# A change to a kernel

A Trainium2 kernel in raw Bass. Each change is traced through the code before it is run; then its result is given, and at the end why.

## The inputs

From the reference program:

~~~python
kernel_name = 'mk_gps_d1_gnn_r8_9fde68'
~~~

The reference program's inputs, by name, type and shape:

~~~text
x: float32 [6250, 256]
src: int32 [200000]
dst: int32 [200000]
edge_weight: float32 [200000]
L0_mix_W_qk: float32 [2, 256, 256]
L0_mix_b_qk: float32 [2, 256]
L0_mix_W_v: float32 [256, 256]
L0_mix_b_v: float32 [256]
L0_mix_gamma: float32 [256]
L0_mix_beta: float32 [256]
L0_ffn_router_w: float32 [8, 256]
L0_ffn_w1: float32 [8, 256, 256]
L0_ffn_b1: float32 [8, 256]
L0_ffn_w2: float32 [8, 256, 256]
L0_ffn_b2: float32 [8, 256]
~~~

## The kernel

This version passes the check below. Parts that the changes do not touch are left out, as marked.

~~~python
from contextlib import ExitStack
import concourse.bass as bass
from concourse import mybir
import numpy as np
F32 = mybir.dt.float32
BF16 = mybir.dt.bfloat16
I32 = mybir.dt.int32
U32 = mybir.dt.uint32
ALU = mybir.AluOpType
ACT = mybir.ActivationFunctionType
AX = mybir.AxisListType
P = 128
N = 6250
D = 256
KC = D // P
E = 200000
NEXP = 8
NXT = (2 * N + NEXP * (P - 1)) // P
EPS = 1e-5
GT = 4
GROUP = GT * P
NG = N // GROUP
TAIL = N - NG * GROUP
NT = NG * GT + 1
NB = NT
NQ = 7
GN, DN = 3, 4
CB = GN + DN
NCH = NQ * CB
REAL = (35, 35, 34, 30, 30, 30, 30)
LP, SP2 = 18, 15
HP = LP // 2
COLS = GN * 2 * LP + DN * 2 * SP2
# ... lines 34 to 45 left out
class Stage:
# ... lines 47 to 53 left out
    def sb(self, name, shape, dt=F32):
        return self.ctx.enter_context(self.nc.sbuf_tensor(f"{self.name}_{name}", shape, dt))
    def ps(self, name, shape, dt=F32):
        return self.ctx.enter_context(self.nc.psum_tensor(f"{self.name}_{name}", shape, dt))
    def sem(self, name):
        return self.ctx.enter_context(self.nc.semaphore(f"{self.name}_{name}"))
def wait_then_pass(eng, sem, value, passed):
    if isinstance(value, int):
        if value > 0:
            eng.wait_ge(sem, value)
        return
    eng.wait_ge(sem, value)
# ... lines 66 to 74 left out
class Bins:
    NV = 5
    NE = DN + GN + 1
    HALVES = 2 * CB
    HOTS = CB + sum(r % 2 for r in REAL)
# ... lines 80 to 89 stand in the diff
    KEEP_AT = BIN_AT + 4
    ROWS_AT = KEEP_AT + 4 * (GN - 1) + 1
    LAST_AT = KEEP_AT + 4 * (CB - 1)
    assert LAST_AT < NB
    LINKS = 1 + LP + 2 + 2 + 1 + CB + 1
    def __init__(self, nc, st, above, iota49, iota128, ident, low_i):
        self.nc, self.above, self.iota49, self.iota128, self.ident, self.low_i = nc, above, iota49, iota128, ident, low_i
        NV, NE = self.NV, self.NE
# ... lines 98 to 111 left out
        self.onehot = st.sb("onehot", [P, LP, CB, NB, 2], BF16)
        RH = st.sb("RH", [P, 2 * HP * NV * NB * 2], BF16)
        self.R = RH[:, :].rearrange("p (j t v b h) -> p j t v b h", j=2, t=HP, v=NV, b=NB)
# ... lines 115 to 121 stand in the diff
        self.SL = SL[:, :].rearrange("p (j t s h) -> p j t s h", j=2, t=HP, s=P)
        self.spare = SL[:, :].bitcast(F32)
# ... lines 124 to 133 stand in the diff
        self.src_i = BH[:, 0:2 * ET].bitcast(I32)
        self.dst_i = BH[:, 2 * ET:4 * ET].bitcast(I32)
# ... lines 136 to 141 stand in the diff
        self.w_left = st.sem("w_left")
        self.pe_c = st.sem("pe_c")
# ... lines 144 to 153 left out
        self.low_ready = st.sem("low_ready")
        self.weighted_done = st.sem("weighted_done")
        self.links, self.count = 0, 0
# ... lines 157 to 160 left out
        self.mm = self.base[0]
# ... lines 162 to 173 left out
    def of_pairs(a, q, k, first, to):
        at = q * COLS + (k * 2 * LP if k < GN else GN * 2 * LP + (k - GN) * 2 * SP2) + 2 * first
        return a[:, at:at + 2 * (to - first)].rearrange("p (t a h) -> p t a h", a=1, h=2)\
            .to_broadcast([P, to - first, NB, 2])
# ... lines 178 to 183 stand in the diff
            self.nc.scalar.copy(self.w1b[:, :], self.ew).then_inc(self.w_cast, 1)
        else:
            act.wait_ge(self.w_left, n)
            self.nc.scalar.copy((self.w2b, self.w3b)[n - 1][:, :], self.rest).then_inc(self.w_cast, 1)
# ... lines 188 to 195 left out
    def link(self, dve, ins):
        self.count += 1
        ins.then_inc(self.c, 1)
        dve.wait_ge(self.c, self.count)
    def dve_consts(self, dve):
# ... lines 201 to 207 stand in the diff
        self.link(dve, last)
# ... lines 209 to 229 left out
    def pe_bounds(self, pe):
# ... lines 231 to 233 left out
        nc.tensor.transpose(self.mm[0:NCH, P:2 * P], self.cmax[:, :], self.ident[:, :]).then_inc(self.pe_c, 1)
    def dve_bounds(self, dve):
        nc = self.nc
        dve.wait_ge(self.pe_c, 1)
# ... lines 238 to 244 left out
    def pe_spread(self, pe):
        pe.wait_ge(self.c, self.BOUNDED)
        self.nc.tensor.matmul(self.mm[:, 0:NCH], self.ones_f[:, :], self.diag[:, :], start=True, stop=True)\
            .then_inc(self.pe_c, 1)
    def dve_relate(self, dve):
        nc = self.nc
        assert self.count == self.BOUNDED, self.count
        dve.wait_ge(self.pe_c, 2)
        nc.vector.tensor_copy(self.low_i[:, :], self.mm[0:1, 0:NCH]).then_inc(self.low_ready, 1)
# ... lines 254 to 263 left out
    def pe_share(self, pe, q, n):
# ... lines 265 to 280 left out
        if 0 <= s < self.HALVES:
            k, part_ = divmod(s, 2)
            a, b = self.half(k, part_)
            if late == 0:
                pe.wait_ge(self.half_made, q * self.HALVES + s + 1)
                if part_ == 0:
                    if q * CB + k >= 2:
                        pe.wait_ge(self.kept, q * CB + k - 1)
# ... lines 289 to 304 left out
    def next_link(self, dve, q, ins):
        self.links += 1
        ins.then_inc(self.chain, 1)
        dve.wait_ge(self.chain, q * self.LINKS + self.links)
    def dve_share(self, dve, q, n):
        nc, onehot, before = self.nc, self.onehot, self.before
# ... lines 311 to 330 left out
        if self.CHAIN_AT <= n < self.BASE_AT:
            for t in range((n - self.CHAIN_AT) * self.LINKS_A_STEP, min((n - self.CHAIN_AT + 1) * self.LINKS_A_STEP, LP)):
                w = CB if t < SP2 else GN
                self.next_link(dve, q, nc.vector.tensor_tensor(before[:, t + 1, 0:w, :, :], before[:, t, 0:w, :, :],
# ... lines 335 to 341 stand in the diff
                                            self.base[i][:, 0:CB * NB])
            self.next_link(dve, q, ins)
            for a, b, end in ((0, GN, LP), (GN, CB, SP2)):
                ins = nc.vector.tensor_tensor(self.total[:, a:b, :], before[:, end, a:b, :, 1],
# ... lines 346 to 350 left out
        if self.SLOT_AT <= n < self.HALF_AT:
            late, part_ = divmod(n - self.SLOT_AT, 2)
            cut = SP2 // 2
            for a, b, w in ((0, cut, CB),) if part_ == 0 else ((cut, SP2, CB), (SP2, LP, GN)):
# ... lines 355 to 360 left out
                ins = nc.vector.tensor_tensor(piece, piece, other, op)
# ... lines 362 to 384 left out
        if n == self.ROWS_AT:
            dve.wait_ge(self.kept, q * CB + GN)
            if q > 0:
                dve.wait_ge(self.rows_taken, q)
            lows = self.lowb[:, q * CB:q * CB + GN].rearrange("p (a c) -> p a c", a=1)
# ... lines 390 to 403 stand in the diff
ROWS = [[P] * GT] * NG + [[TAIL]]
def norm_stage(nc, x, W_k, b_k, src_t, dst_t, ew_t, xn_dram, xnT_dram, keyT, gmax, ident, bins):
# ... lines 406 to 408 left out
    with Stage(nc, "ln") as st:
# ... lines 410 to 423 left out
        keyed = st.sem("keyed")
# ... lines 425 to 438 left out
        evacuated = st.sem("evacuated")
# ... lines 440 to 446 stand in the diff
                def load(g):
# ... lines 448 to 470 left out
            def _(pool):
                pool.dma_start(wk[:, :, :], W_k.rearrange("(c p) e -> p c e", p=P)).then_inc(w_in, 16)
                with nc.allow_non_contiguous_dma(reason="one column per feature block"):
                    pool.dma_start(bk[:, :], b_k.rearrange("(c p) -> p c", p=P)).then_inc(w_in, 16)
                bins.pool_parts(pool)
            @block.vector
            def _(dve):
# ... lines 478 to 615 left out
def mix_stage(nc, x, W_q, b_q, W_v, b_v, gamma, beta, xn_dram, xnT_dram, h, keyT, gmax, ident, bins):
    PB = 3
    U = 2 * NG + 1
    with Stage(nc, "mix") as st:
# ... lines 620 to 660 left out
        pe_c = st.sem("pe_c")
# ... lines 662 to 668 left out
        W_LOADS = 6
# ... lines 670 to 676 stand in the diff
        xnT_view = xnT_dram.rearrange("(c p) n -> p c n", p=P)
        def tiles_of(u):
            return ROWS[u // 2][2 * (u % 2):2 * (u % 2) + 2]
        with nc.Block() as block:
            @block.sync
            def _(sp):
                def load_xn(g):
# ... lines 684 to 687 left out
                    sp.dma_start(dst, node_view(xn_dram, g, ROWS[g])).then_inc(xn_in[g % 2], 16)
# ... lines 689 to 694 left out
                        sp.dma_start(dst[:, :], src.rearrange("(c p) -> p c", p=P)).then_inc(w_in, 16)
# ... lines 696 to 701 stand in the diff
                    w, r = sum(ROWS[g]), ROWS[g][0]
# ... lines 703 to 710 left out
            def _(pe):
                bins.pe_bounds(pe)
                def turn(u):
# ... lines 714 to 717 left out
                    for i, r in enumerate(tiles_of(u)):
                        at = (2 * (u % 2) + i) * P
# ... lines 720 to 827 left out
            def _(pool):
                pool.wait_ge(exped, NG + 1)
                pool.wait_ge(c, FINAL)
                for g in range(NG + 1):
                    n, r = len(ROWS[g]), ROWS[g][0]
                    pool.wait_ge(xq_done, g + 1)
                    if n == GT:
                        out, a, b = h[:, g * GT:(g + 1) * GT, :], xg[:, g % 2, :, :], \
                            qbias[:, :].rearrange("p (a d) -> p a d", a=1).to_broadcast([P, GT, D])
                    else:
                        out, a, b = h[:r, g * GT, :], xg[:r, g % 2, 0, :], qbias[:r, :]
                    nc.gpsimd.tensor_tensor(out, a, b, ALU.add).then_inc(h_done, 1)
            @block.vector
            def _(dve):
# ... lines 842 to 863 left out
                def link(ins):
                    links[0] += 1
                    ins.then_inc(c, 1)
                    dve.wait_ge(c, links[0])
# ... lines 868 to 907 left out
                dve.wait_ge(pe_c, 3)
# ... lines 909 to 926 left out
def edge_stage(nc, xn_dram, sum_dram, low_i, flag, h, ident, iota128, bins, router_w, rwT, logits, hn_dram):
    with Stage(nc, "edge") as st:
        NE, AHEAD = bins.NE, 5
        recb, recd, scale = bins.recb, bins.recd, bins.scale
        most1 = st.sb("most1", [P, 1])
        row_i = st.sb("row_i", [P, 2, NB * GN], I32)
# ... lines 933 to 946 stand in the diff
        hnb = bins.spare[:, 0:HB * D].rearrange("p (j d) -> p j d", j=HB)
        at = HB * D
        hnT = bins.spare[:, at:at + 2 * D].rearrange("p (j k r) -> p j k r", j=2, k=KC)
# ... lines 950 to 955 left out
        at += 2 * HB
        std, rstd = (bins.spare[:, at + i * HB:at + (i + 1) * HB] for i in range(2))
        at += 2 * HB
# ... lines 959 to 965 stand in the diff
        c = st.sem("c")
        hot_done = st.sem("hot_done")
        weighted_done = bins.weighted_done
        gathered = [st.sem(f"gathered{j}") for j in range(AHEAD)]
        a_done = st.sem("a_done")
        a_kept = st.sem("a_kept")
        stepped = st.sem("stepped")
        summed = st.sem("summed")
# ... lines 974 to 988 left out
        with nc.Block() as block:
            @block.sync
            def _(sp):
# ... lines 992 to 1000 stand in the diff
                    sp.dma_start(node_view(sum_dram, g, ROWS[g]), src).then_inc(h_saved[g % 4], 16)
                load_windows(1)
                for q in range(2, NQ):
                    sp.wait_ge(stepped, (q - 1) * NB)
                    load_windows(q)
                sp.wait_ge(bins.half_binned, NQ * bins.HALVES)
# ... lines 1007 to 1014 left out
            def _(pool):
                for q in range(NQ):
                    pool.wait_ge(bins.rows_ready, q + 1)
                    nc.gpsimd.tensor_copy(row_i[:, q % 2, :], bins.next_rows[:, :, :].rearrange("p b c -> p (b c)"))\
                        .then_inc(bins.rows_taken, 1)
                    pool.wait_ge(bins.rows_taken, q + 1)
                    for b in range(NB):
                        t = q * NB + b
                        if t >= AHEAD:
                            pool.wait_ge(stepped, t - AHEAD + 1)
                        for i in range(GN):
                            pool.indirect_dma_start(
                                out=G[:, t % AHEAD, i, :], out_offset=None, in_=xn_dram,
                                in_offset=bass.IndirectOffsetOnAxis(ap=row_i[:, q % 2, b * GN + i:b * GN + i + 1],
                                                                    axis=0)).then_inc(gathered[t % AHEAD], 16)
            @block.tensor
            def _(pe):
# ... lines 1032 to 1046 left out
                def route(b):
                    if b == 2:
                        pe.wait_ge(bins.decoded, NQ)
                        pe.wait_ge(rw_in, 16)
                        for k in range(KC):
                            last = nc.tensor.transpose(tp[0][:, k * NEXP:(k + 1) * NEXP], rws[:, k * P:(k + 1) * P],
                                                       ident[0:NEXP, 0:NEXP])
                        last.then_inc(rw_turned, 1)
                    if b == 5:
                        pe.wait_ge(rw_out, 1)
                    if 0 <= b - 5 < NT:
                        turn(b - 5)
                    if 0 <= b - 7 < NT:
                        score(b - 7)
                def products(q, b):
                    t = q * NB + b
# ... lines 1063 to 1086 stand in the diff
                    pe.wait_ge(win_in[q % 2], (q // 2 + 1) * 16 * DN)
                    for b in range(NB):
                        products(q, b)
                        if q + 1 == NQ and b == 0:
                            pe.wait_ge(flag_in, 1)
                            nc.tensor.transpose(mm[0:1, 0:P], most1[:, :], ident[:, :])
                            nc.tensor.transpose(mm[0:1, P:P + NCH], bins.span[:, :], ident[0:NCH, 0:NCH]).then_inc(bounds, 1)
# ... lines 1094 to 1096 left out
            def _(act):
                def keep(q, b):
                    t = q * NB + b
                    j = t % 2
# ... lines 1101 to 1107 stand in the diff
                    if t >= 2:
# ... lines 1109 to 1115 stand in the diff
                    act.wait_ge(var_done, 2 * t + 2)
                    if t >= HB:
# ... lines 1118 to 1127 left out
                def route(b):
                    if b == 2:
                        act.wait_ge(rw_turned, 1)
                        nc.scalar.copy(rwT[:, :, :].rearrange("p c e -> p (c e)"), tp[0][:, 0:KC * NEXP]).then_inc(rw_out, 1)
                    if 0 <= b - 3 < NT:
                        root(b - 3)
                    if 0 <= b - 6 < NT:
                        turn_out(b - 6)
# ... lines 1136 to 1150 left out
            def _(dve):
                def one_hots(q, b):
                    t = q * NB + b
                    if t >= 2:
                        dve.wait_ge(a_done, t - 1)
                        dve.wait_ge(weighted_done, t - 1)
# ... lines 1157 to 1168 stand in the diff
                    if q == 0 and b % GT == 0:
# ... lines 1170 to 1176 stand in the diff
                    nc.vector.bn_stats(stats[0:r, t % 2, :], h[0:r, t, :]).then_inc(var_done, 1)
                    dve.wait_ge(var_done, 2 * t + 1)
                    nc.vector.bn_aggr(mv[0:r, t % HB, :], stats[0:r, t % 2, :]).then_inc(var_done, 1)
                def normalise(t):
# ... lines 1181 to 1187 left out
                    nc.vector.tensor_scalar(hnb[0:r, t % HB, :], h[0:r, t, :], mv[0:r, t % HB, 0:1],
                                            rstd[0:r, t % HB:t % HB + 1], ALU.subtract, ALU.mult).then_inc(hn_done, 1)
                    dve.wait_ge(hn_done, t + 1)
                    nc.vector.tensor_tensor(h[0:r, t, :], h[0:r, t, :], hnb[0:r, t % HB, :], ALU.add).then_inc(h_done, 1)
                def route(b):
                    if b == 0:
# ... lines 1194 to 1199 stand in the diff
                        normalise(b - 4)
                one_hots(0, 0)
                for q in range(NQ):
# ... lines 1203 to 1244 stand in the diff
        dst_i = st.sb("dst_i", [P, ET], I32)
# ... lines 1246 to 1286 left out
        passed = {e: st.sem(f"passed_{e}") for e in ("sp", "pool", "pe", "dve")}
# ... lines 1288 to 1375 left out
                        def link(ins):
                            k[0] += 1
                            ins.then_inc(c, 1)
                            wait_then_pass(dve, c, t * STEP + k[0], passed["dve"])
# ... lines 1380 to 1406 left out
                        def link(ins):
                            k[0] += 1
                            ins.then_inc(normed, 1)
                            wait_then_pass(dve, normed, t * NORM + k[0], passed["dve"])
# ... lines 1411 to 1427 left out
def ffn_stage(nc, logits, w1, b1, w2, b2, h, ident, above, iota8, iota128, hn_dram, ys_dram, b2p_dram, out):
    with Stage(nc, "ffn") as st:
# ... lines 1430 to 1433 left out
        order = st.sb("order", [P, NXT])
        number = st.sb("number", [P, NT])
# ... lines 1436 to 1447 left out
def route_block(nc, logits, share, place, expert, order, number, b1, w2, b2, b1T, w2s, b2e, b2p, wx_in, bias_in, b2p_dram,
                above, iota8, iota128,
                ident):
    NE = NT * NEXP
    with Stage(nc, "route") as st:
# ... lines 1453 to 1457 left out
        total = st.sb("total", [P, NT])
# ... lines 1459 to 1468 left out
        rank = st.sb("rank", [P, NT, NEXP])
        n_i = st.sb("n_i", [P, NEXP], I32)
        tiles = st.sb("tiles", [P, NEXP])
        tend = st.sb("tend", [P, NEXP])
        first = st.sb("first", [P, NEXP])
# ... lines 1474 to 1484 stand in the diff
        ones_f = st.sb("ones_f", [P, P])
        b2q = st.sb("b2q", [NEXP, 3, D], BF16)
# ... lines 1487 to 1492 stand in the diff
        act_c = st.sem("act_c")
        pool_c = st.sem("pool_c")
        pe_c = st.sem("pe_c")
        def over_e(a):
# ... lines 1497 to 1503 stand in the diff
            def _(act):
                act.wait_ge(c, SHIFTED)
                nc.scalar.activation(prob[:, :, :], prob[:, :, :], ACT.Exp).then_inc(act_c, 1)
                act.wait_ge(wx_in, 64)
                nc.scalar.copy(b2q[:, 0, :], b2e[:, :]).then_inc(act_c, 1)
                for k in range(2):
                    act.wait_ge(pool_c, NUMBERED + k + 1)
                    nc.scalar.copy(b2q[:, k + 1, :], b2r[:, k, :]).then_inc(act_c, 1)
            @block.sync
            def _(sp):
                sp.dma_start(b2e[:, :], b2).then_inc(wx_in, 16)
                sp.dma_start(w2s[:, :, :, :], w2.rearrange("e (c p) f -> p e c f", p=P)).then_inc(wx_in, 16)
                with nc.allow_non_contiguous_dma(reason="one column per hidden block and expert"):
                    for k in range(KC):
                        sp.dma_start(b1T[:, k, :], b1[:, k * P:(k + 1) * P].rearrange("e p -> p e")).then_inc(wx_in, 16)
                sp.wait_ge(act_c, EXPED + 3)
                sp.dma_start(b2p_dram.rearrange("k (e f) -> e k f", f=D), b2q[:, :, :]).then_inc(bias_in, 16)
                sp.wait_ge(bias_in, 16)
                sp.dma_start(b2p[:, :, :].rearrange("k e f -> k (e f)"), b2p_dram).then_inc(bias_in, 16)
            @block.gpsimd
            def _(pool):
                pool.iota(number_i[:, :], [[P, NT]], base=0, channel_multiplier=1).then_inc(pool_c, 1)
                for k in range(2):
                    pool.wait_ge(act_c, EXPED + k + 1)
                    if k:
                        pool.wait_ge(pool_c, NUMBERED + 1)
                    nc.gpsimd.tensor_tensor(b2r[:, k, :], b2r[:, 0, :] if k else b2e[:, :], b2q[:, k, :],
                                            ALU.subtract).then_inc(pool_c, 1)
                pool.wait_ge(c, COUNTED)
                pool.affine_select(out=cnt[:, :, :], in_=cnt[:, :, :], compare_op=ALU.is_ge, fill=0.0, base=N - 1,
                                   pattern=[[-P, NT], [0, NEXP]], channel_multiplier=-1).then_inc(pool_c, 1)
            @block.tensor
            def _(pe):
                pe.wait_ge(c, CAST)
# ... lines 1538 to 1543 stand in the diff
            @block.vector
            def _(dve):
                v = nc.vector
                n = [0]
                def link(ins):
                    n[0] += 1
                    ins.then_inc(c, 1)
                    dve.wait_ge(c, n[0])
# ... lines 1552 to 1582 left out
                dve.wait_ge(pe_c, 1)
# ... lines 1584 to 1590 left out
                link(v.tensor_scalar_add(n_i[:, :], cum[:, NT - 1, :], float(P - 1)))
                link(v.tensor_single_scalar(n_i[:, :], n_i[:, :], 7, op=ALU.arith_shift_right))
                link(v.tensor_copy(tiles[:, :], n_i[:, :]))
# ... lines 1594 to 1625 stand in the diff
    T2 = (NT + 1) // 2
    PIECES = [(k, a, b) for k in range(2) for a, b in ((0, T2 // 2), (T2 // 2, T2))]
    with Stage(nc, "list") as st:
        own = st.sb("own", [P, 2])
# ... lines 1630 to 1639 left out
        at = st.sb("at", [P, 2, T2, NXT, 2], BF16)
        value = st.sb("value", [P, 2, T2, 2, NXT, 2], BF16)
        rows = st.sb("rows", [P, 2, T2, P, 2], BF16)
# ... lines 1643 to 1654 stand in the diff
                                                value[:r, k, t // 2, :, :, t % 2].rearrange("p v c -> p (v c)"),
                                                start=n == 0 and t == 0, stop=n == len(PIECES) - 1 and t == NT - 1)
                last.then_inc(summed, 1)
            @block.vector
            def _(dve):
                v = nc.vector
                n = [0]
                def link(ins):
                    n[0] += 1
                    ins.then_inc(c, 1)
                    dve.wait_ge(c, n[0])
# ... lines 1666 to 1679 left out
                def over_pairs(x, a, b):
                    return x[:, :, :].rearrange("p (a c) h -> p a c h", a=1).to_broadcast([P, b - a, x.shape[1], 2])
                for k, a, b in PIECES:
# ... lines 1683 to 1689 stand in the diff
                link(v.tensor_copy(low[:, :], listed[:, NXT:2 * NXT]))
                link(v.scalar_tensor_tensor(found[:, :], listed[:, 0:NXT], float(2 * P), low[:, :], ALU.mult, ALU.add))
# ... lines 1692 to 1695 left out
def expert_block(nc, hn_dram, ys_dram, w1, b1T, w2s, b2p, wx_in, bias_in, token, target, expert, share, number, iota128, h,
                 out, ident):
    AHEAD = 7
# ... lines 1699 to 1703 left out
    with Stage(nc, "exp") as st:
# ... lines 1705 to 1727 left out
        pe_c = st.sem("pe_c")
# ... lines 1729 to 1738 left out
        passed = {e: st.sem(f"passed_{e}") for e in ("sp",)}
        both = ys_dram.rearrange("(n k) d -> n (k d)", k=2)
# ... lines 1741 to 1873 left out
                def link(ins):
                    n[0] += 1
                    ins.then_inc(c, 1)
                    dve.wait_ge(c, n[0])
# ... lines 1878 to 1915 left out
    xn_dram = nc.dram_tensor("xn_scratch", [N, D], F32).ap()
# ... lines 1917 to 1921 left out
        ident = st.sb("ident", [P, P])
# ... lines 1923 to 1926 left out
        iota128 = st.sb("iota128", [P, P])
        iota49 = st.sb("iota49", [P, NB], BF16)
        iota_i = st.sb("iota_i", [P, P], I32)
        flag = st.sb("flag", [1, 1], I32)
        low_i = st.sb("low_i", [1, NCH], I32)
# ... lines 1932 to 1967 left out
    columns, at = [], 0
# ... lines 1969 to 1971 left out
        spare = np.repeat(tiles[at + k - 1:at + k], wide - k, axis=0)
# ... lines 1973 to 1996 left out
~~~

## The check

Each version is built for the chip and then run in the instruction-level simulator with its race detector on. The run must end, and the outputs must be finite and agree with the reference within bounds. A version can fail by a data race, a semaphore race, a deadlock, NaN or inf, wrong values, a read of memory that it has not written, or a refusal by the build. The simulator fills memory that was never written with NaN and refuses most reads of bytes that still belong to an earlier tile.

## Change 1, to the kernel above

~~~diff
--- before.py
+++ after.py
@@ -80,10 +80,11 @@
     HOT_AT = 0
     HOT_STEPS = 4
     CHAIN_AT = HOT_AT + HOT_STEPS
-    LINKS_A_STEP = 5
+    LINKS_A_STEP = 4
     CHAIN_STEPS = -(-LP // LINKS_A_STEP)
     BASE_AT = CHAIN_AT + CHAIN_STEPS
-    SLOT_AT = BASE_AT + 1
+    START_AT = BASE_AT + 1
+    SLOT_AT = START_AT + 1
     SLOT_STEPS = 4
     HALF_AT = SLOT_AT + SLOT_STEPS
     BIN_AT = HALF_AT + 2
@@ -115,7 +116,7 @@
         BH = st.sb("BH", [P, (LP + 1) * CB * NB * 2], BF16)
         self.before = BH[:, :].rearrange("p (t c b h) -> p t c b h", t=LP + 1, c=CB, b=NB)
         self.start = st.sb("start", [P, CB, NB, 2], BF16)
-        self.total = st.sb("total", [P, CB, NB], BF16)
+        self.total = RH[:, 0:CB * NB].rearrange("p (c b) -> p c b", c=CB)
         self.slot = st.sb("slot", [P, LP, CB, 2], BF16)
         self.most = st.sb("most", [P, NQ])
         SL = st.sb("SL", [P, 2 * HP * P * 2], BF16)
@@ -124,10 +125,10 @@
         self.raw = st.sb("raw", [P, CB, NV, NB])
         self.ones_f = self.raw[0:NCH, 0, :, :].rearrange("p v b -> p (v b)")[:, 0:P]
         self.diag = self.raw[0:NCH, 0, :, :].rearrange("p v b -> p (v b)")[:, P:P + NCH]
-        self.recb = st.sb("recb", [P, NB, NE], BF16)
-        self.recd = st.sb("recd", [P, NB, DN])
-        self.scale = st.sb("scale", [P, NB, CB])
-        self.part = st.sb("part", [P, CB, NB])
+        self.recb = st.sb("recb", [P, 2, NB, NE], BF16)
+        self.recd = st.sb("recd", [P, 2, NB, DN], BF16)
+        self.scale = st.sb("scale", [P, 2, NB, CB])
+        self.part = self.spare[:, 0:CB * NB].rearrange("p (k b) -> p k b", k=CB)
         self.next_rows = st.sb("next_rows", [P, NB, GN], I32)
         self.iota128b = st.sb("iota128b", [P, P, 2], BF16)
         self.iota49b = st.sb("iota49b", [P, NB, 2], BF16)
@@ -136,6 +137,8 @@
         self.ew = RH[:, 0:2 * ET].bitcast(F32)
         self.rest = RH[:, 2 * ET:4 * ET].bitcast(F32)
         self.dst_f = SL[:, 0:2 * ET].bitcast(F32)
+        self.win0 = st.sb("win0", [P, DN, D])
+        self.win_in = [st.sem(f"win_in{j}") for j in range(2)]
         self.e_in = st.sem("e_in")
         self.c = st.sem("c")
         self.w_cast = st.sem("w_cast")
@@ -178,6 +181,11 @@
     def sp_load(self, sp, src_t, dst_t, ew_t):
         for d, x in ((self.src_i, src_t), (self.dst_i, dst_t), (self.ew, ew_t)):
             sp.dma_start(d, x).then_inc(self.e_in, 16)
+    def sp_windows(self, sp, xn_dram):
+        sp.wait_ge(self.low_ready, 1)
+        for i in range(DN):
+            first = sp.value_load(self.low_i[0:1, GN + i:GN + i + 1], min_val=0, max_val=N - P)
+            sp.dma_start(self.win0[:, i, :], xn_dram[bass.ds(first, P), :]).then_inc(self.win_in[0], 16)
     def act_parts(self, act, n):
         if n == 0:
             act.wait_ge(self.e_in, 48)
@@ -201,7 +209,7 @@
         nc = self.nc
         nc.vector.memset(self.ones[:, :], 1.0)
         nc.vector.memset(self.ones_f[:, :], 1.0)
-        nc.vector.memset(self.recb[:, :, self.NE - 1:self.NE], 0.0)
+        nc.vector.memset(self.recb[:, :, :, self.NE - 1:self.NE], 0.0)
         for i in range(2):
             nc.vector.tensor_copy(self.iota128b[:, :, i], self.iota128[:, :])
             last = nc.vector.tensor_copy(self.iota49b[:, :, i], self.iota49[:, :])
@@ -335,7 +343,7 @@
                                                                onehot[:, t, 0:w, :, :], ALU.add))
             if n == self.BASE_AT - 1:
                 dve.sem_inc(self.counted, 1)
-        if n == self.SLOT_AT:
+        if n == self.START_AT:
             dve.wait_ge(self.based, q + 1)
             for i in range(2):
                 ins = nc.vector.tensor_copy(self.start[:, :, :, i].rearrange("p c b -> p (c b)"),
@@ -390,14 +398,14 @@
             nc.vector.tensor_tensor(self.next_rows[:, :, :], self.raw[:, 0:GN, 1, :].rearrange("p k b -> p b k"),
                                     lows.to_broadcast([P, NB, GN]), ALU.add).then_inc(self.rows_ready, 1)
     def dve_decode(self, dve, q):
-        nc, raw = self.nc, self.raw
+        nc, raw, d = self.nc, self.raw, q % 2
         dve.wait_ge(self.kept, (q + 1) * CB)
-        if q > 0:
-            dve.wait_ge(self.weighted_done, q * NB)
+        if q > 1:
+            dve.wait_ge(self.weighted_done, (q - 1) * NB)
         self.next_link(dve, q, nc.vector.tensor_tensor(self.part[:, :, :], raw[:, :, 2, :], raw[:, :, 3, :], ALU.add))
-        nc.vector.tensor_copy(self.recb[:, :, 0:CB], raw[:, :, 0, :].rearrange("p k b -> p b k"))
-        nc.vector.tensor_copy(self.recd[:, :, :], raw[:, GN:CB, 1, :].rearrange("p k b -> p b k"))
-        nc.vector.tensor_tensor(self.scale[:, :, :], self.part[:, :, :].rearrange("p k b -> p b k"),
+        nc.vector.tensor_copy(self.recb[:, d, :, 0:CB], raw[:, :, 0, :].rearrange("p k b -> p b k"))
+        nc.vector.tensor_copy(self.recd[:, d, :, :], raw[:, GN:CB, 1, :].rearrange("p k b -> p b k"))
+        nc.vector.tensor_tensor(self.scale[:, d, :, :], self.part[:, :, :].rearrange("p k b -> p b k"),
                                 raw[:, :, 4, :].rearrange("p k b -> p b k"), ALU.add).then_inc(self.decoded, 1)
         dve.wait_ge(self.decoded, q + 1)
         assert self.links == self.LINKS, self.links
@@ -440,7 +448,7 @@
         xnT_view = xnT_dram.rearrange("(c p) n -> p c n", p=P)
         PIECES = {3: [("list", 0), ("list", 1)], 4: [("list", 2), ("list", 3)], 5: [("list", 4)], 6: [("bin", 0)],
                   7: [("bin", 1)], 8: [("bin", 2)], 9: [("bin", 3)], 10: [("bin", 4)], 11: [("bin", 5)],
-                  12: [("bin", 6), ("bin", 7)]}
+                  12: [("bin", 6), ("bin", 7), ("bin", 8)]}
         with nc.Block() as block:
             @block.sync
             def _(sp):
@@ -670,7 +678,7 @@
         SUMS, FINAL = 4, 14
         FIRST = Bins.BASE_AT
         order = list(range(FIRST, NB))
-        IN_SUMS = {u: [order.pop(0) for _ in range(2 if u in (5, 10, 15) else 1)] for u in range(U)}
+        IN_SUMS = {u: [order.pop(0) for _ in range(2 if u in (2, 5, 10, 15) else 1)] for u in range(U)}
         IN_CHAIN = [[order.pop(0) for _ in range(k)] for k in (1, 2, 1, 2)]
         IN_MIX = {g: order[g:g + 1] for g in range(NG + 1)}
         assert sorted(sum(IN_SUMS.values(), []) + sum(IN_CHAIN, []) + sum(IN_MIX.values(), [])) == list(range(FIRST, NB))
@@ -696,6 +704,7 @@
                 sp.dma_start(bv[:, :], b_v.rearrange("(a e) -> a e", a=1)).then_inc(w_in, 16)
                 for g in range(2, NG + 1):
                     load_xn(g)
+                bins.sp_windows(sp, xn_dram)
                 sp.wait_ge(p_turned, U)
                 sp.wait_ge(p_used, U)
                 for g in range(NG + 1):
@@ -933,14 +942,15 @@
         row = st.sb("row", [1, 3])
         bad = st.sb("bad", [1, 3])
         bad1 = st.sb("bad1", [1, 1])
-        win = st.sb("win", [P, 2 * DN, D])
+        win = [bins.win0, st.sb("win1", [P, DN, D])]
         hots = st.sb("hots", [P, 2, NE // 2, P, 2], BF16)
         row_hots = st.sb("row_hots", [P, 2, DN, P])
         weighted = st.sb("weighted", [P, 2, CB, P])
         A = st.sb("A", [P, 2, DN, P])
         G = st.sb("G", [P, AHEAD, GN, D])
-        ap = [st.ps(f"ap{j}", [P, DN * P]) for j in range(2)]
-        op = [st.ps(f"op{j}", [P, D]) for j in range(2)]
+        OB = 3
+        ap = st.ps("ap", [P, DN * P])
+        op = [st.ps(f"op{j}", [P, D]) for j in range(OB)]
         mm = bins.mm
         LASTQ = NQ - 1
         HB = 4
@@ -959,7 +969,7 @@
         eps = bins.spare[:, at:at + 1]
         tp = bins.bp_all
         scores = bins.base[1][:, 0:NT * NEXP].rearrange("p (t e) -> p t e", e=NEXP)
-        win_in = [st.sem(f"win_in{j}") for j in range(2)]
+        win_in = bins.win_in
         h_saved = [st.sem(f"h_saved{j}") for j in range(4)]
         flag_in = st.sem("flag_in")
         bounds = st.sem("bounds")
@@ -992,9 +1002,10 @@
                 def load_windows(q):
                     for i in range(DN):
                         first = sp.value_load(low_i[0:1, q * CB + GN + i:q * CB + GN + i + 1], min_val=0, max_val=N - P)
-                        sp.dma_start(win[:, q % 2 * DN + i, :], xn_dram[bass.ds(first, P), :]).then_inc(win_in[q % 2], 16)
-                load_windows(0)
+                        sp.dma_start(win[q % 2][:, i, :], xn_dram[bass.ds(first, P), :]).then_inc(win_in[q % 2], 16)
                 for g in range(NG + 1):
+                    if g >= 3:
+                        sp.wait_ge(stepped, (g - 2) * GT)
                     if g >= 4:
                         sp.wait_ge(h_saved[g % 4], 16 * (g // 4))
                     src = h[:, g * GT:(g + 1) * GT, :] if g < NG else h[0:TAIL, g * GT, :]
@@ -1063,24 +1074,24 @@
                     j = t % 2
                     rb = t % AHEAD
                     pe.wait_ge(weighted_done, t + 1)
-                    if t >= 2:
-                        pe.wait_ge(a_kept, t - 1)
+                    if t >= 1:
+                        pe.wait_ge(a_kept, t)
                     for i in range(DN):
-                        last = nc.tensor.matmul(ap[j][:, i * P:(i + 1) * P], row_hots[:, j, i, :],
+                        last = nc.tensor.matmul(ap[:, i * P:(i + 1) * P], row_hots[:, j, i, :],
                                                 weighted[:, j, GN + i, :], start=True, stop=True)
                     last.then_inc(a_done, 1)
                     if q + 1 < NQ:
                         bins.pe_share(pe, q + 1, b)
                     else:
                         route(b)
-                    if t >= 2:
-                        pe.wait_ge(summed, t - 1)
+                    if t >= OB:
+                        pe.wait_ge(summed, t - OB + 1)
                     pe.wait_ge(gathered[rb], (t // AHEAD + 1) * 16 * GN)
                     for i in range(GN):
-                        nc.tensor.matmul(op[j][:, :], weighted[:, j, i, :], G[:, rb, i, :], start=i == 0, stop=False)
+                        nc.tensor.matmul(op[t % OB][:, :], weighted[:, j, i, :], G[:, rb, i, :], start=i == 0, stop=False)
                     pe.wait_ge(a_kept, t + 1)
                     for i in range(DN):
-                        last = nc.tensor.matmul(op[j][:, :], A[:, j, i, :], win[:, q % 2 * DN + i, :], start=False,
+                        last = nc.tensor.matmul(op[t % OB][:, :], A[:, j, i, :], win[q % 2][:, i, :], start=False,
                                                 stop=i == DN - 1)
                     last.then_inc(stepped, 1)
                 for q in range(NQ):
@@ -1101,7 +1112,7 @@
                     act.wait_ge(a_done, t + 1)
                     if t >= 2:
                         act.wait_ge(stepped, t - 1)
-                    nc.scalar.copy(A[:, j, :, :].rearrange("p c s -> p (c s)"), ap[j][:, :]).then_inc(a_kept, 1)
+                    nc.scalar.copy(A[:, j, :, :].rearrange("p c s -> p (c s)"), ap[:, :]).then_inc(a_kept, 1)
                 def weigh(q, b):
                     t = q * NB + b
                     act.wait_ge(hot_done, t + 1)
@@ -1109,7 +1120,7 @@
                         act.wait_ge(stepped, t - 1)
                     for i in (*range(GN, CB), *range(GN)):
                         last = nc.scalar.activation(weighted[:, t % 2, i, :], hots[:, t % 2, i // 2, :, i % 2], ACT.Copy,
-                                                    scale=scale[:, b, i:i + 1])
+                                                    scale=scale[:, q % 2, b, i:i + 1])
                     last.then_inc(weighted_done, 1)
                 def root(t):
                     r = rows_of(t)
@@ -1157,12 +1168,12 @@
                     nc.vector.tensor_tensor(
                         hots[:, t % 2, :, :, :],
                         bins.iota128b[:, :, :].rearrange("p (a s) h -> p a s h", a=1).to_broadcast([P, NE // 2, P, 2]),
-                        recb[:, b, :].rearrange("p (t a h) -> p t a h", a=1, h=2).to_broadcast([P, NE // 2, P, 2]),
+                        recb[:, q % 2, b, :].rearrange("p (t a h) -> p t a h", a=1, h=2).to_broadcast([P, NE // 2, P, 2]),
                         ALU.is_equal)
                     nc.vector.tensor_tensor(
                         row_hots[:, t % 2, :, :],
                         iota128[:, :].rearrange("p (a s) -> p a s", a=1).to_broadcast([P, DN, P]),
-                        recd[:, b, :].rearrange("p (c a) -> p c a", a=1).to_broadcast([P, DN, P]),
+                        recd[:, q % 2, b, :].rearrange("p (c a) -> p c a", a=1).to_broadcast([P, DN, P]),
                         ALU.is_equal).then_inc(hot_done, 1)
                 def finish(q, b):
                     dve.wait_ge(stepped, q * NB + b + 1)
@@ -1170,7 +1181,23 @@
                         g = b // GT
                         dve.wait_ge(h_saved[g % 4], 16 * (g // 4 + 1))
                     r = TAIL if b == NB - 1 else P
-                    nc.vector.tensor_tensor(h[:r, b, :], h[:r, b, :], op[(q * NB + b) % 2][:r, :], ALU.add).then_inc(summed, 1)
+                    nc.vector.tensor_tensor(h[:r, b, :], h[:r, b, :], op[(q * NB + b) % OB][:r, :], ALU.add).then_inc(summed, 1)
+                def flag_chain():
+                    dve.wait_ge(bounds, 1)
+                    links = [0]
+                    def link(ins):
+                        links[0] += 1
+                        ins.then_inc(c, 1)
+                        dve.wait_ge(c, links[0])
+                    spans = mm[0:1, P:P + NCH].rearrange("p (q k) -> p q k", q=NQ)
+                    nc.vector.tensor_reduce(bad[:, 0:1], mm[0:1, 0:P], AX.X, ALU.max)
+                    nc.vector.tensor_reduce(bad[:, 1:2], spans[:, :, GN:CB], AX.XY, ALU.max)
+                    link(nc.vector.tensor_reduce(bad[:, 2:3], spans[:, :, 0:GN], AX.XY, ALU.max))
+                    nc.vector.tensor_single_scalar(row[:, 0:1], bad[:, 0:1], float(P), op=ALU.is_gt)
+                    nc.vector.tensor_single_scalar(row[:, 1:2], bad[:, 1:2], float(P), op=ALU.is_ge)
+                    link(nc.vector.tensor_single_scalar(row[:, 2:3], bad[:, 2:3], float(2 * P), op=ALU.is_ge))
+                    link(nc.vector.tensor_reduce(bad1[:, :], row[:, 0:3], AX.X, ALU.max))
+                    link(nc.vector.tensor_copy(flag[:, :], bad1[:, :]))
                 def measure(t):
                     r = rows_of(t)
                     dve.wait_ge(summed, LASTQ * NB + t + 1)
@@ -1194,6 +1221,8 @@
                         dve.wait_ge(bins.half_binned, NQ * bins.HALVES)
                         nc.vector.memset(logits[:, :, :], 0.0)
                         nc.vector.memset(eps, EPS)
+                    if b == 8:
+                        flag_chain()
                     if 0 <= b - 2 < NT:
                         measure(b - 2)
                     if 0 <= b - 4 < NT:
@@ -1203,42 +1232,29 @@
                     for b in range(NB):
                         if b + 1 < NB:
                             one_hots(q, b + 1)
+                        elif q + 1 < NQ:
+                            one_hots(q + 1, 0)
                         if b >= 2:
                             finish(q, b - 2)
+                        elif q > 0:
+                            finish(q - 1, NB - 2 + b)
                         if q + 1 < NQ:
                             bins.dve_share(dve, q + 1, b)
+                            if b == NB - 2:
+                                bins.dve_decode(dve, q + 1)
+                                if q + 2 == NQ:
+                                    nc.vector.tensor_reduce(most1[:, :], bins.most[:, :], AX.X, ALU.max).then_inc(flag_in, 1)
                         else:
                             route(b)
-                    if q + 1 < NQ:
-                        bins.dve_decode(dve, q + 1)
-                        one_hots(q + 1, 0)
-                        if q + 2 == NQ:
-                            nc.vector.tensor_reduce(most1[:, :], bins.most[:, :], AX.X, ALU.max).then_inc(flag_in, 1)
-                    finish(q, NB - 2)
-                    if q + 1 == NQ:
-                        route(NB)
-                    finish(q, NB - 1)
+                finish(LASTQ, NB - 2)
+                route(NB)
+                finish(LASTQ, NB - 1)
                 for b in range(NB + 1, NB + 4):
                     route(b)
                 dve.wait_ge(h_done, NT)
                 dve.wait_ge(scored, NT)
                 nc.vector.tensor_copy(logits[:, 0:NT - 1, :], scores[:, 0:NT - 1, :])
                 nc.vector.tensor_copy(logits[0:TAIL, NT - 1, :], scores[0:TAIL, NT - 1, :])
-                dve.wait_ge(bounds, 1)
-                links = [0]
-                def link(ins):
-                    links[0] += 1
-                    ins.then_inc(c, 1)
-                    dve.wait_ge(c, links[0])
-                spans = mm[0:1, P:P + NCH].rearrange("p (q k) -> p q k", q=NQ)
-                nc.vector.tensor_reduce(bad[:, 0:1], mm[0:1, 0:P], AX.X, ALU.max)
-                nc.vector.tensor_reduce(bad[:, 1:2], spans[:, :, GN:CB], AX.XY, ALU.max)
-                link(nc.vector.tensor_reduce(bad[:, 2:3], spans[:, :, 0:GN], AX.XY, ALU.max))
-                nc.vector.tensor_single_scalar(row[:, 0:1], bad[:, 0:1], float(P), op=ALU.is_gt)
-                nc.vector.tensor_single_scalar(row[:, 1:2], bad[:, 1:2], float(P), op=ALU.is_ge)
-                link(nc.vector.tensor_single_scalar(row[:, 2:3], bad[:, 2:3], float(2 * P), op=ALU.is_ge))
-                link(nc.vector.tensor_reduce(bad1[:, :], row[:, 0:3], AX.X, ALU.max))
-                link(nc.vector.tensor_copy(flag[:, :], bad1[:, :]))
 def any_edges_stage(nc, src_t, dst_t, ew_t, xn_dram, sum_dram, hn_dram, flag, h, rwT, logits, ident, below):
     with Stage(nc, "any") as st:
         src_i = st.sb("src_i", [P, ET], I32)
@@ -1474,11 +1490,10 @@
         pos = st.sb("pos", [P, NT])
         number_i = st.sb("number_i", [P, NT], I32)
         weight = st.sb("weight", [P, NEXP])
-        ge = st.sb("ge", [P, NEXP - 1, NXT])
-        key = st.sb("key", [P, NXT])
+        ge = st.sb("ge", [P, NEXP - 1])
+        gw = st.sb("gw", [P, NEXP - 1])
         part = st.sb("part", [P, NXT])
         own = st.sb("own", [P, 1])
-        own_i = st.sb("own_i", [P, 1], I32)
         own_e = st.sb("own_e", [P, 1])
         at = st.sb("at", [P, 1])
         put = st.sb("put", [P, 2, NXT])
@@ -1487,6 +1502,7 @@
         b2r = st.sb("b2r", [NEXP, 2, D])
         ordered = st.ps("ordered", [P, NXT])
         owned = st.ps("owned", [1, NXT])
+        keyed = st.ps("keyed", [P, NXT])
         pre = st.ps("pre", [P, NE])
         tot = st.ps("tot", [P, NE])
         c = st.sem("c")
@@ -1497,7 +1513,7 @@
             return a[:, :].rearrange("p (t a) -> p t a", a=1).to_broadcast([P, NT, NEXP])
         def over_t(a):
             return a[:, :].rearrange("p (a e) -> p a e", a=1).to_broadcast([P, NT, NEXP])
-        SHIFTED, COUNTED, CAST, PLACED = 3, 18, 19, 40
+        SHIFTED, COUNTED, CAST, KEYED, PLACED = 3, 18, 19, 35, 40
         NUMBERED, SELECTED, EXPED = 1, 4, 1
         with nc.Block() as block:
             @block.scalar
@@ -1538,6 +1554,8 @@
                 flat = cntb[:, :, :].rearrange("p t e -> p (t e)")
                 nc.tensor.matmul(pre[:, :], above[:, :], flat, start=True, stop=True)
                 nc.tensor.matmul(tot[:, :], onesb[:, :], flat, start=True, stop=True).then_inc(pe_c, 1)
+                pe.wait_ge(c, KEYED)
+                nc.tensor.matmul(keyed[:, :], ones_f[:, :], part[:, :], start=True, stop=True).then_inc(pe_c, 1)
                 pe.wait_ge(c, PLACED)
                 nc.tensor.matmul(ordered[:, :], ones_f[0:NXT, :], put[0:NXT, 0, :], start=True, stop=True)
                 nc.tensor.matmul(owned[:, :], ones_f[0:NXT, 0:1], put[0:NXT, 1, :], start=True, stop=True).then_inc(pe_c, 1)
@@ -1594,32 +1612,26 @@
                 link(v.tensor_tensor_scan(tend[:, :], ones[:, 0:NEXP], tiles[:, :], 0.0, ALU.mult, ALU.add))
                 link(v.tensor_tensor(first[:, :], tend[:, :], tiles[:, :], ALU.subtract))
                 v.tensor_scalar(weight[:, :], tiles[:, :], -float(NEXP), 1.0, ALU.mult, ALU.add)
-                link(v.tensor_tensor(ge[:, :, :],
-                                     iota128[:, 0:NXT].rearrange("p (a c) -> p a c", a=1).to_broadcast([P, NEXP - 1, NXT]),
-                                     tend[:, 0:NEXP - 1].rearrange("p (e a) -> p e a", a=1)
-                                     .to_broadcast([P, NEXP - 1, NXT]), ALU.is_ge))
-                link(v.tensor_tensor(ge[:, :, :], ge[:, :, :],
-                                     weight[:, 0:NEXP - 1].rearrange("p (e a) -> p e a", a=1)
-                                     .to_broadcast([P, NEXP - 1, NXT]), ALU.mult))
-                link(v.tensor_reduce(part[:, :], ge[:, :, :].rearrange("p e c -> p c e"), AX.X, ALU.add))
-                link(v.scalar_tensor_tensor(key[:, :], iota128[:, 0:NXT], float(NEXP), part[:, :], ALU.mult, ALU.add))
-                link(v.tensor_tensor(part[:, :], key[:, :], ident[:, 0:NXT], ALU.mult))
-                link(v.tensor_reduce(own[:, :], part[:, :], AX.X, ALU.add))
-                v.tensor_copy(own_i[:, :], own[:, :])
-                link(v.tensor_scalar(part[:, :], key[:, :], own[:, 0:1], None, ALU.is_lt))
-                v.tensor_reduce(at[:, :], part[:, :], AX.X, ALU.add)
-                link(v.tensor_single_scalar(own_i[:, :], own_i[:, :], NEXP - 1, op=ALU.bitwise_and))
-                link(v.tensor_copy(own_e[:, :], own_i[:, :]))
+                link(v.tensor_scalar(ge[:, :], tend[:, 0:NEXP - 1], number[:, 0:1], None, ALU.is_le))
+                link(v.tensor_tensor(gw[:, :], ge[:, :], weight[:, 0:NEXP - 1], ALU.mult))
+                v.tensor_reduce(own_e[:, :], ge[:, :], AX.X, ALU.add)
+                link(v.tensor_reduce(own[:, :], gw[:, :], AX.X, ALU.add))
+                link(v.scalar_tensor_tensor(own[:, :], number[:, 0:1], float(NEXP), own[:, :], ALU.mult, ALU.add))
+                link(v.tensor_scalar(part[:, :], ident[:, 0:NXT], own[:, 0:1], None, ALU.mult))
+                assert n[0] == KEYED, n
+                link(v.tensor_scalar_mul(first[:, :], first[:, :], float(P)))
+                link(v.tensor_tensor(rank[:, :, :], rank[:, :, :], over_t(first), ALU.add))
+                dve.wait_ge(pe_c, 2)
+                link(v.tensor_scalar(part[:, :], keyed[:, :], own[:, 0:1], None, ALU.is_lt))
+                link(v.tensor_reduce(at[:, :], part[:, :], AX.X, ALU.add))
                 v.tensor_scalar(put[:, 0, :], iota128[:, 0:NXT], at[:, 0:1], number[:, 0:1], ALU.is_equal, ALU.mult)
                 link(v.tensor_scalar(put[:, 1, :], iota128[:, 0:NXT], at[:, 0:1], own_e[:, 0:1], ALU.is_equal, ALU.mult))
                 assert n[0] == PLACED, n
-                link(v.tensor_scalar_mul(first[:, :], first[:, :], float(P)))
-                link(v.tensor_tensor(rank[:, :, :], rank[:, :, :], over_t(first), ALU.add))
                 for k in range(2):
                     link(v.tensor_tensor(eq[:, :, :], oh[k][:, :, :], rank[:, :, :], ALU.mult))
                     link(v.tensor_reduce(pos[:, :], eq[:, :, :], AX.X, ALU.add))
                     link(v.tensor_copy(place[:, k, :], pos[:, :]))
-                dve.wait_ge(pe_c, 2)
+                dve.wait_ge(pe_c, 3)
                 link(v.tensor_copy(order[:, :], ordered[:, :]))
                 link(v.tensor_copy(expert[:, :], owned[:, :]))
 def list_block(nc, place, token, target, order, number, iota128):
@@ -1643,12 +1655,21 @@
         listed = st.ps("listed", [P, 2 * NXT])
         c = st.sem("c")
         made = st.sem("made")
+        scaled = st.sem("scaled")
         summed = st.sem("summed")
+        AT = 4
         with nc.Block() as block:
+            @block.scalar
+            def _(act):
+                for n, (k, a, b) in enumerate(PIECES):
+                    act.wait_ge(c, AT + n + 1)
+                    nc.scalar.activation(value[:, k, a:b, 1, :, :], at[:, k, a:b, :, :], ACT.Copy, scale=own[:, k:k + 1])\
+                        .then_inc(scaled, 1)
             @block.tensor
             def _(pe):
                 for n, (k, a, b) in enumerate(PIECES):
                     pe.wait_ge(made, n + 1)
+                    pe.wait_ge(scaled, n + 1)
                     for t in range(2 * a, min(2 * b, NT)):
                         r = TAIL if t == NT - 1 else P
                         last = nc.tensor.matmul(listed[:, :], rows[:r, k, t // 2, :, t % 2],
@@ -1683,7 +1704,7 @@
                     link(v.tensor_tensor(at[:, k, a:b, :, :], over_pairs(line, a, b), of_pairs(in_tile[:, k, :], a, b, NXT),
                                          ALU.is_equal))
                     v.tensor_tensor(value[:, k, a:b, 0, :, :], at[:, k, a:b, :, :], of_pairs(tile_b, a, b, NXT), ALU.mult)
-                    v.tensor_scalar(value[:, k, a:b, 1, :, :], at[:, k, a:b, :, :], own[:, k:k + 1], None, ALU.mult)
+                    assert n[0] == AT + PIECES.index((k, a, b)) + 1, n
                     v.tensor_tensor(rows[:, k, a:b, :, :], over_pairs(slot, a, b), of_pairs(in_row[:, k, :], a, b, P),
                                     ALU.is_equal).then_inc(made, 1)
                 dve.wait_ge(summed, 1)
~~~

### Trace

1. Hunks in order.
- Constants: `LINKS_A_STEP` 4, new `START_AT`, later steps shift.
- `total` aliases `RH`; `recb`, `recd`, `scale` get two slots; `recd` becomes BF16; `part` aliases `spare` (`SL`).
- `win0`, `win_in` move into `Bins`; new `sp_windows`.
- `recb` memset re-indexed; `start` copy moves to `START_AT`.
- `dve_decode`: slot `d = q % 2`, later wait on `weighted_done`.
- `PIECES` gains `("bin", 8)`; `IN_SUMS` doubles at u = 2; `mix_stage` calls `sp_windows`.
- `edge_stage`: one PSUM `ap`, three `op`; new `stepped` wait before saving `h`; new `a_kept`, `summed` waits; slot indices; `flag_chain` at `b == 8`; DVE loop reordered.
- `route_block`: new `ge`, `gw`, PSUM `keyed`, `KEYED = 35`, one more `pe_c`.
- `list_block`: ScalarE writes `value[..., 1]`, semaphore `scaled`, `AT = 4`.

2. Constants. Before: `CHAIN_STEPS` 4, `BASE_AT` 8, `SLOT_AT` 9, `HALF_AT` 13, `BIN_AT` 15, `KEEP_AT` 19, `ROWS_AT` 28, `LAST_AT` 43. After: ceil(18/4) = 5, `BASE_AT` 9, `START_AT` 10, `SLOT_AT` 11, `HALF_AT` 15, `BIN_AT` 17, `KEEP_AT` 21, `ROWS_AT` 30, `LAST_AT` 45 < 49. `PIECES` now names bins 0..8, nine steps, equal to `BASE_AT`. Chain steps cover t = 0..17.

3. `order`: `range(9, 49)` holds 40. U = 25. `IN_SUMS` takes 25 + 4 = 29, `IN_CHAIN` 6, leaving 5 for `IN_MIX` slices over 13 groups. Before: 41 − 28 − 6 = 7. The assert holds, since 5 ≤ 13.

4. `total` over `RH`. For q = 0, can the write at n = 10 hit `ew` or `rest` still in use? Those are consumed by the `act_parts` casts and the left-out `pool_parts` steps. The order against ScalarE's reads of `rest` lies in left-out lines. For q ≥ 1, the PE reads `R` of share q−1 in its binning steps. DVE passed `dve.wait_ge(self.kept, q * CB)` in `dve_decode(q-1)`, and the keeps copy those products, so the reads are over. The readers of `total` (lines 346–350) follow its write directly, and `R` refills from `HALF_AT` 15; those lines are left out.

5. `part` over `SL`. It is written after `wait_ge(self.kept, (q + 1) * CB)`, when the PE's reads of `SL` for share q are done. It is read after `next_link`, and `wait_ge(self.decoded, q + 1)` precedes later DVE writes. In the last quarter `hnb` shares these bytes. `normalise` is on DVE after that `decoded` wait, and the PE's `route(2)` waits on `decoded >= NQ`. Closed.

6. Decode slots. `dve_decode(q)` now runs in quarter q−1 at b = 47. It overwrites slot `q % 2`, last used by quarter q−2, which covers t < (q−1)·49. ScalarE's reads of `scale` are covered by `weighted_done >= (q-1)*NB`. For q = 2 that is 49, covering t = 0..48. DVE's reads of `recb` and `recd` for those t came before `hot_done`, which `weigh` waited on, so the same wait orders them. Can `kept >= (q+1)*CB` arrive at b = 47? The last keep is at step 45. If ScalarE issues it near its own step 45 or 46, it needs hots up to t = 47 at most, which DVE has issued by b = 47. The ScalarE loop is left out. `dve_share` at n = 48 follows the `links` assert; its steps there are left out too.

7. `recd` in BF16. The window row offsets are below 128 unless the flag is raised, and these are exact in BF16. `is_equal` mixes the F32 `iota128` with a BF16 input; the Trainium skill, "VectorE: DVE Perf Modes", states that compute is fp32 internally. A rounded value of 256 or more matches no value in 0..127 either way.

8. Single `ap`. Write t waits for `a_kept >= t`, which is the copy of t−1. `keep(t)` waits for `a_done >= t+1`. The accesses alternate strictly. PSUM count in `edge_stage`: before 2 + 2 tensors, after 1 + 3, so there is no growth in banks.

9. Three `op` slots. Write t waits for `summed >= t-2`, the finish of t−3, the same slot. Finishes are issued in t order: at (q, 0) t = 49q−2, at (q, 1) t = 49q−1, at (q, 2) t = 49q. DVE at global step t finishes t−2 and needs `stepped >= t-1`; the PE at t−2 needs finish t−5, already issued. `one_hots(t+1)` needs `a_done >= t`, from PE step t−1, which first needs step t−2 issued. No cycle. `finish(q-1, 47)` reads `h[47]`, and `finish(q, 47)` comes 49 steps later; it is ordered through `stepped` and the PE's wait on `summed`.

10. The new SP wait. Save g ≥ 3 needs `stepped >= 4(g-2)`. `finish(0, 4g)` needs `h_saved` of g, at DVE step 4g+2. `stepped >= 4g-8` needs PE step 4g−9, which needs only finishes up to 4g−12, group g−3. For g = 12: 40, with finishes to 37. No cycle. `load_windows(1)` follows, before the PE needs it at t = 49.

11. `win0`. Four DMAs give `win_in[0]` 64, the PE's wait for q = 0; q = 2 expects 128. `low_ready >= 1` orders the `value_load` after the `low_i` copy. The removed `load_windows(0)` held no wait. Could SP block on `low_ready` while DVE needs the later xnT loads? `dve_relate` must precede binning steps interleaved in the sums, which SP already awaits through `p_used`. Whether the end of the mix block tolerates DMAs still in flight is not visible; the Trainium skill does not say.

12. `flag_chain` at `b == 8`. `bounds` rises after `products(6, 0)` and a wait on `flag_in`, raised at (5, 47). It reads `mm = base[0]`, while the PE's `score` writes `base[1]` and `turn` writes `bp_all`; these are different tensors. The same-engine links are unchanged from the old block. `most1` is now reduced straight after the `decoded` wait, following earlier linked writes.

13. `route_block` links. Before, from `first`: ge, ge, part, key, part, own, part, own_i, own_e, put = 10 links ending at 40, so `first` is link 30. After: ge 31, gw 32, own 33, own 34, part 35 = `KEYED`; first 36, rank 37, part 38, at 39, put 40 = `PLACED`. Both asserts hold. `weight` and `own_e` are unlinked but are followed by a linked instruction before their reads. The rewrite of `part` at link 38 follows `pe_c >= 2`, which the `keyed` matmul raises. `keyed[:, c]` = sum over p of ident[p, c]·own[p] = own[c], the old key. `tend <= p` matches the old `c >= tend`. `own_e` = count of `ge` equals key & 7, as key = 8(...) + count with count ≤ 7. `ones_f` is now read over all 128 partitions and `number` a few links earlier; their writers are left out. PSUM: five banks.

14. `list_block`. ScalarE piece n waits for `c >= 5+n`, the link writing `at`; the assert checks this against left-out links. `own` is written earlier in that chain. DVE and ScalarE write disjoint halves `0` and `1` of `value`; after that link both only read piece n of `at`. The PE waits on `made` and `scaled`.

15. SBUF. `edge_stage` nets: win 8192 → 8192, `recb` +784, `recd` 0, `scale` +1372, `part` −1372, `total` −686, about +98 B. Earlier stages gain about 4.2 KiB from `win0`; their totals cannot be formed.

16. Weighing. No printed line shows a fault. The open risks are the alias of `total` on `RH` and space in the earlier stages. The riskiest visible access is the `dve_decode` write to slot `d` and `part`, closed by `wait_ge(self.weighted_done, (q - 1) * NB)` and `wait_ge(self.kept, (q + 1) * CB)`. The forecast is a pass.

Verdict before the run: it passes the check (chance of passing: 62 in 100).

### Result

The version passed the check. It also gave the right result on a Trainium2 chip.

## Why change 1 passed

A near version failed with a data race:

~~~text
PsumBankConflict: PSUM bank conflict (core 0): PE WRITE(edge_op0) and the earlier DVE READ(edge_op0) both use PSUM bank 6, partitions 0-31, and nothing orders them: the earlier instruction is DVE instruction #431 and engine PE is only synchronized with DVE instructions through #426.
Prior Instruction I-18065 : DVE TensorTensor wait:S[edge_h_saved0]>=16 out=[dt.float32@all_xn_set:[[12544, 128], [1, 256]]] in=[dt.float32@all_xn_set:[[12544, 128], [1, 256]], dt.float32@edge_op0_set:[[512, 128], [1, 256]]] op=AluOpType.add  update:S[edge_summed]++1
[cut]
~~~

From that version to this one:

~~~diff
--- before.py
+++ after.py
@@ -949,8 +949,7 @@
         A = st.sb("A", [P, 2, DN, P])
         G = st.sb("G", [P, AHEAD, GN, D])
-        ap = [st.ps(f"ap{j}", [P, DN * P]) for j in range(2)]
-        OB = 4
-        op_banks = [st.ps(f"op{j}", [P, 2 * D]) for j in range(2)]
-        op = [op_banks[j % 2][:, j // 2 * D:(j // 2 + 1) * D] for j in range(OB)]
+        OB = 3
+        ap = st.ps("ap", [P, DN * P])
+        op = [st.ps(f"op{j}", [P, D]) for j in range(OB)]
         mm = bins.mm
         LASTQ = NQ - 1
@@ -1076,8 +1075,8 @@
                     rb = t % AHEAD
                     pe.wait_ge(weighted_done, t + 1)
-                    if t >= 2:
-                        pe.wait_ge(a_kept, t - 1)
+                    if t >= 1:
+                        pe.wait_ge(a_kept, t)
                     for i in range(DN):
-                        last = nc.tensor.matmul(ap[j][:, i * P:(i + 1) * P], row_hots[:, j, i, :],
+                        last = nc.tensor.matmul(ap[:, i * P:(i + 1) * P], row_hots[:, j, i, :],
                                                 weighted[:, j, GN + i, :], start=True, stop=True)
                     last.then_inc(a_done, 1)
@@ -1114,5 +1113,5 @@
                     if t >= 2:
                         act.wait_ge(stepped, t - 1)
-                    nc.scalar.copy(A[:, j, :, :].rearrange("p c s -> p (c s)"), ap[j][:, :]).then_inc(a_kept, 1)
+                    nc.scalar.copy(A[:, j, :, :].rearrange("p c s -> p (c s)"), ap[:, :]).then_inc(a_kept, 1)
                 def weigh(q, b):
                     t = q * NB + b
~~~

The tightest place is the ring of `op` accumulators. This change defers `finish(q - 1, NB - 2 + b)` into the next quarter and loosens the PE's wait to `summed >= t - OB + 1`.

That wait orders write t only after the finish of t − `OB`. It is enough only if no other live slot shares the bank. The Trainium skill, "PSUM — Partial Sum Buffer", says to guard PSUM by bank and quadrant, not by address: a PE write beside a VectorE read of other columns still collides.

Here `op = [st.ps(f"op{j}", [P, D]) for j in range(OB)]` makes three tensors, and `ap` shrinks to one, guarded by `pe.wait_ge(a_kept, t)`. That each tensor gets a bank to itself is the allocator's doing and is not printed; the passing run supports it.

The near version cut four slots from two tensors, so slots 0 and 2 both lay in `edge_op0`. With `OB = 4`, `if t >= OB` skips the wait at t = 2. The message shows I-18065, waiting on `edge_h_saved0>=16`, which is `finish(0, 0)`, reading bank 6 unordered against a PE write, which is `products(0, 2)` into slot 2: write 0 is ordered before the read through `stepped`, and write 4 waits for `summed >= 1`. The two-slot kernel was protected by `pe.wait_ge(summed, t - 1)`.

The trace in hindsight. The forecast was right. Step 9 decided it: write t waits for the finish of t−3, the same slot. It never asked whether the three 1 KiB `op` tensors share a bank, the very fault of the near version, and step 8's "no growth in banks" counted tensors. Step 16 named `dve_decode` as riskiest instead of `op`.

Two counts are off, and neither changes a conclusion. In step 10, `stepped >= 40` needs PE step 39, whose wait `summed >= 37` covers the finishes of t = 0..36, so finishes to 36, not 37. In step 15, `win0` is 4096 B per partition, and with the other 98 B the gain is about 4.1 KiB, not 4.2.

Steps 4, 6, 11, 13, 14 and 15 rested on left-out lines or on totals that could not be formed. The pass settles these for this input: the `total` alias on `RH`, space for `win0`, the window DMAs issued in `mix_stage`, the writers of `ones_f` and `number`, and `AT = 4`.

To carry over. When a ring of PSUM accumulators gains slots and the PE's wait is loosened to match, map each slot to its bank. Then check that the wait covers the last reader of every slot in that bank, including the first trips where the wait is skipped.
